# A change to a kernel

A Trainium2 kernel in raw Bass. Each change is traced through the code before it is run; then its result is given, and at the end why.

## The inputs

From the reference program:

~~~python
kernel_name = 'mk_xattn_ffn_d1_seqx_r4_7d3f17'
~~~

The reference program's inputs, by name, type and shape:

~~~text
x: float32 [2, 512, 1024]
ctx_4096: float32 [2, 1024, 1024]
L0_xattn_Wq: float32 [1024, 4096]
L0_xattn_Wk: float32 [1024, 1024]
L0_xattn_Wv: float32 [1024, 1024]
L0_xattn_Wo: float32 [4096, 1024]
L0_xattn_q_norm_w: float32 [128]
L0_xattn_k_norm_w: float32 [128]
L0_ffn_A: float32 [64, 16, 1024]
L0_ffn_B: float32 [64, 1024, 16]
L0_ffn_Wr: float32 [64, 1024]
~~~

## The kernel

This version passes the check below. Parts that the changes do not touch are left out, as marked.

~~~python
import concourse.bass as bass
from concourse import mybir
from contextlib import ExitStack
F32 = mybir.dt.float32
F32R = mybir.dt.float32r
ACT = mybir.ActivationFunctionType
ALU = mybir.AluOpType
AX = mybir.AxisListType
P = 128
NB = 2
SQ = 512
SC = 1024
SK = SC + SQ
D = 1024
# ... lines 15 to 19 left out
QT = SQ // P
KT = SK // P
CW = 512
# ... lines 23 to 33 left out
def projections(nc, x, ctx_t, w_kvq, q_norm, k_norm, ident, xt, arena_a, arena_b, loads, s_st, kd_s, v_s, q_s):
# ... lines 35 to 37 left out
    PIECE = DC * CTX_PIECE
# ... lines 39 to 52 left out
    with ExitStack() as ctx:
        def sb(name, shape, dt=F32):
            return ctx.enter_context(nc.sbuf_tensor(name, shape, dt))
        def sem(name):
            return ctx.enter_context(nc.semaphore(name))
        kvc_hi = arena_a[:, :].rearrange("p (j t) -> p j t", j=DC)
        kvc_lo = arena_b[:, :].rearrange("p (j t) -> p j t", j=DC)
        kvx_hi = sb("kvx_hi", [P, DC, SQ], F32R)
        kvx_lo = sb("kvx_lo", [P, DC, SQ], F32R)
        w_hi = sb("w_hi", [P, 2, DC, CW], F32R)
        w_lo = sb("w_lo", [P, 2, DC, CW], F32R)
        stage = sb("stage_a", [P, 2, PIECE])
# ... lines 65 to 134 left out
        def _(sp):
            def load(item, free, src):
                sp.wait_ge(s_lo, free)
                sp.dma_start(stage[:, item % 2, :].rearrange("p (j n) -> p j n", j=src.shape[1]),
                             src).then_inc(s_stage[item % 2], 16)
            with sp.Fori(0, NB) as b:
                ctx_b = ctx_t[bass.ds(b, 1), :, :].rearrange("o (j p) t -> p (o j) t", p=P)
                for i, (kind, ci, p) in enumerate(head_items):
# ... lines 143 to 147 left out
                    if i == SHARED - 1:
                        for t in range(2):
                            sp.wait_ge(s_xtr, b * 2 * QT + 2 * QT)
                            sp.dma_start(xt[:, t, :], x[bass.ds(b * SQ + t * P, P), :]).then_inc(s_x[t], 16)
                    if i == 5:
                        for t in range(2, QT):
                            sp.wait_ge(s_xtr, b * 2 * QT + 2 * QT + 2 * (t - 1))
                            sp.dma_start(xt[:, t % 2, :], x[bass.ds(b * SQ + t * P, P), :]).then_inc(s_x[t % 2], 16)
# ... lines 156 to 164 left out
            loads.key(sp, 0, 0)
            for n in range(GRP):
                loads.query(sp, 0, n)
            loads.value(sp, 0, 0)
        @block.gpsimd
        def _(pool):
            pool.sem_inc(s_lo, ITEMS)
            nc.gpsimd.memset(ident[:, :], 0.0).then_inc(s_id, 1)
            pool.wait_ge(s_id, 1)
            nc.gpsimd.affine_select(out=ident[:, :], in_=ident[:, :], compare_op=ALU.not_equal, fill=1.0, base=0,
                                    pattern=[[-1, P]], channel_multiplier=1).then_inc(s_id, 1)
            def split(item, ready, done, free, hi, lo):
                raw = stage[:, item % 2, :].rearrange("p (j n) -> p j n", j=hi.shape[1])
                pool.wait_ge(s_stage[item % 2], ready)
                pool.wait_ge(s_unit, free)
                pool.sem_inc(s_carry, 1)
# ... lines 181 to 212 left out
        def _(pe):
            pe.sem_inc(s_unit, UNITS)
            pe.sem_inc(s_xtr, 2 * QT)
            pe.sem_inc(s_tr, NORMS)
            pe.wait_ge(s_id, 2)
            def product(u, wbuf, t, rest_ready=None):
                hi, lo, cols = tokens(t)
                for j in range(DC):
                    if rest_ready is not None and j == WROWS:
                        pe.wait_ge(s_lo, rest_ready)
                    if rest_ready is not None and j in (0, WROWS, WROWS + WROWS // 2):
                        pe.wait_ge(s_flo, {0: 3, WROWS: 5, WROWS + WROWS // 2: 6}[j])
                    if rest_ready is not None and j == DC // 2:
# ... lines 226 to 229 left out
            def transposes(m, free):
                pe.wait_ge(s_elo, free)
                for h in range(HPC):
                    last = nc.tensor.transpose(ps_t[:, m % 2, h * P:(h + 1) * P],
                                               kn[:, source(m), h * P:(h + 1) * P], ident[:, :])
                last.then_inc(s_tr, 1)
            with pe.Fori(0, NB) as b:
                for u, (kind, ci, t) in enumerate(PLAN):
# ... lines 238 to 250 left out
                    if u in SPREAD_AT:
                        tt = SPREAD_AT[u]
                        for e in range(2):
# ... lines 254 to 256 left out
                            for j in range(HPC):
                                last = nc.tensor.transpose(
                                    ps_x[:, e, j * P:(j + 1) * P],
                                    xt[:, tt % 2, (e * HPC + j) * P:(e * HPC + j + 1) * P], ident[:, :])
# ... lines 261 to 292 left out
        def _(act):
            act.sem_inc(s_elo, OUTS)
            act.dma_start(wn[:, 0:1], q_norm.rearrange("(p a) -> p a", a=1)).then_inc(s_w, 16)
            act.dma_start(wn[:, 1:2], k_norm.rearrange("(p a) -> p a", a=1)).then_inc(s_w, 16)
            for i, item in enumerate(head_items[:SHARED]):
                hi, lo = split_target(*item)
                raw = stage[:, i % 2, :].rearrange("p (j n) -> p j n", j=hi.shape[1])
                act.wait_ge(s_stage[i % 2], 16 * (i // 2 + 1))
                for rows in halves(hi):
                    nc.scalar.activation(hi[:, rows, :], raw[:, rows, :], ACT.Copy).then_inc(s_fhi, 1)
            act.wait_ge(s_fhi, 2 * SHARED)
            act.sem_inc(s_hi, SHARED)
# ... lines 305 to 307 left out
            nc.scalar.activation(wqs[:, 0:1], wqs[:, 1:2], ACT.Copy, scale=wn[:, 1:2]).then_inc(s_wqs, 1)
# ... lines 309 to 316 left out
            def key_hi(m, ready, stored):
                act.wait_ge(s_tr, ready)
                act.wait_ge(s_st[m % 2], stored)
                nc.scalar.activation(e_hi[:, m % 2, :], ps_t[:, m % 2, :], ACT.Copy).then_inc(s_ehi, 1)
            def query_hi(m, ready, stored):
                act.wait_ge(s_tr, ready)
                act.wait_ge(s_st[m % 2], stored)
                nc.scalar.activation(e_hi[:, m % 2, :], ps_t[:, m % 2, :], ACT.Copy, scale=wqs[:, 0:1])\
# ... lines 325 to 335 left out
            with act.Fori(0, NB) as b:
                for u, (kind, ci, t) in enumerate(PLAN):
# ... lines 338 to 346 left out
                    if kind == "v":
# ... lines 348 to 350 left out
                        nc.scalar.activation(e_hi[:, u % 2, :], ps_u[:, u % 4, :], ACT.Copy).then_inc(s_ehi, 1)
# ... lines 352 to 354 left out
                    if u in SPREAD_AT:
                        tt = SPREAD_AT[u]
                        for e in range(2):
                            act.wait_ge(s_xtr, b * 2 * QT + 2 * QT + 2 * tt + e + 1)
                            nc.scalar.activation(
                                kvx_hi[:, e * HPC:(e + 1) * HPC, tt * P:(tt + 1) * P],
                                ps_x[:, e, :].rearrange("p (j t) -> p j t", j=HPC), ACT.Copy).then_inc(s_xhi, 1)
# ... lines 362 to 386 left out
                dst_hi, dst_lo = (q[HEADS - HPC:HEADS, bass.ds(b, 1), :, SQ - P:SQ].rearrange("h o d t -> d (h o) t")
# ... lines 388 to 390 left out
        def _(dve):
            dve.sem_inc(s_kn, NORMS)
            dve.sem_inc(s_ssum, NORMS)
            dve.sem_inc(s_xlo, 2 * QT)
            for s in range(2):
                dve.sem_inc(s_st[s], 32)
            for i, item in enumerate(head_items[:SHARED]):
                hi, lo = split_target(*item)
                raw = stage[:, i % 2, :].rearrange("p (j n) -> p j n", j=hi.shape[1])
# ... lines 400 to 404 left out
                dve.sem_inc(s_lo, 1)
# ... lines 406 to 413 left out
            def normed(u, m, slot, nth, tr_free):
                dve.wait_ge(s_sqrt, nth)
                nc.vector.reciprocal(ss[:, m % 2, 2, :], ss[:, m % 2, 1, :]).then_inc(s_rs, 1)
                dve.wait_ge(s_rs, nth)
                dve.wait_ge(s_tr, tr_free)
                nc.vector.tensor_tensor(kn[:, slot, :].rearrange("p (h d) -> p h d", h=HPC),
                                        ps_u[:, u % 4, :].rearrange("p (h d) -> p h d", h=HPC),
                                        ss[:, m % 2, 2, :].rearrange("p (h a) -> p h a", a=1).to_broadcast([P, HPC, DH]),
# ... lines 422 to 432 left out
            with dve.Fori(0, NB) as b:
                link = 0
                for u, (kind, ci, t) in enumerate(PLAN):
# ... lines 436 to 458 left out
                    if u in NORM_AT:
# ... lines 460 to 466 left out
                        dve.sem_inc(s_carry, 1)
# ... lines 468 to 473 left out
                        nc.vector.reciprocal(ln_r[:, tt % 2, 1:2], ln_r[:, tt % 2, 0:1]).then_inc(s_dv, 1)
# ... lines 475 to 491 left out
class TokenNorm:
    NE = D // CW
    def __init__(self, nc, ctx, acc, y, ident):
        def sem(name):
            return ctx.enter_context(nc.semaphore(name))
        self.nc, self.acc, self.ident = nc, acc, ident
        self.y_hi = y[:, 0:DC * SQ].rearrange("p (j t) -> p j t", j=DC)
        self.y_lo = y[:, DC * SQ:2 * DC * SQ].rearrange("p (j t) -> p j t", j=DC)
# ... lines 500 to 509 left out
    def norm_vector(self, dve, t, yn):
        nc, st, mv, r = self.nc, self.st, self.mv, self.r
        for e in range(self.NE):
            ins = nc.vector.bn_stats(st[:, e, :], self.acc[:, t, e * CW:(e + 1) * CW])
# ... lines 514 to 519 left out
        nc.vector.reciprocal(r[:, 1:2], r[:, 0:1]).then_inc(self.s_link, 1)
# ... lines 521 to 523 left out
        nc.vector.tensor_scalar(yn[:, t % 2, 0:D], self.acc[:, t, :], mv[:, 0:1], r[:, 1:2],
# ... lines 525 to 529 left out
    def spread_tensor(self, pe, t, yn, banks):
        pe.wait_ge(self.s_yn, t + 1)
        for e in range(self.NE):
            if t:
                pe.wait_ge(self.s_xlo, self.NE * (t - 1) + e + 1)
            for j in range(HPC):
                c = e * HPC + j
                last = self.nc.tensor.transpose(banks[:, e, j * P:(j + 1) * P], yn[:, t % 2, c * P:(c + 1) * P],
                                                self.ident[:, :])
            last.then_inc(self.s_xtr, 1)
    def spread_scalar(self, act, t, banks):
        n = t % QT
        for e in range(self.NE):
            act.wait_ge(self.s_xtr, self.NE * t + e + 1)
            self.nc.scalar.activation(self.y_hi[:, e * HPC:(e + 1) * HPC, n * P:(n + 1) * P],
                                      banks[:, e, :].rearrange("p (j t) -> p j t", j=HPC), ACT.Copy)\
                .then_inc(self.s_xhi, 1)
    def spread_vector(self, dve, t, banks):
        n = t % QT
        for e in range(self.NE):
            dve.wait_ge(self.s_xhi, self.NE * t + e + 1)
            rows, cols = slice(e * HPC, (e + 1) * HPC), slice(n * P, (n + 1) * P)
            self.nc.vector.tensor_tensor(self.y_lo[:, rows, cols],
                                         banks[:, e, :].rearrange("p (j t) -> p j t", j=HPC),
                                         self.y_hi[:, rows, cols].bitcast(F32), ALU.subtract).then_inc(self.s_xlo, 1)
class Loads:
    def __init__(self, nc, ctx, arena_a, arena_b, kd_s, v_s, q_s):
        def sem(name):
            return ctx.enter_context(nc.semaphore(name))
        n_kd = NB * SK
        self.k_hi = arena_a[:, 0:n_kd].rearrange("p (b t) -> p b t", b=NB)
        self.k_lo = arena_a[:, n_kd:2 * n_kd].rearrange("p (b t) -> p b t", b=NB)
        self.q_hi = arena_a[:, 2 * n_kd:].rearrange("p (n t) -> p n t", n=GRP)
        self.v_hi = arena_b[:, 0:n_kd].rearrange("p (b t d) -> p b t d", b=NB, t=KT)
        self.v_lo = arena_b[:, n_kd:2 * n_kd].rearrange("p (b t d) -> p b t d", b=NB, t=KT)
        self.q_lo = arena_b[:, 2 * n_kd:].rearrange("p (n t) -> p n t", n=GRP)
        self.kd_s, self.v_s, self.q_s = kd_s, v_s, q_s
        self.s_k = [sem("l_k0"), sem("l_k1")]
        self.s_v = [sem("l_v0"), sem("l_v1")]
        self.s_q = [sem(f"l_q{n}") for n in range(GRP)]
    def key(self, eng, g, b):
        for dst, src in zip((self.k_hi, self.k_lo), self.kd_s):
            eng.dma_start(dst[:, b, :].bitcast(F32), src[bass.ds(g, 1), b, :, :].rearrange("o d t -> d (o t)"))\
                .then_inc(self.s_k[b], 16)
    def value(self, eng, g, b):
        for dst, src in zip((self.v_hi, self.v_lo), self.v_s):
            eng.dma_start(dst[:, b, :, :].rearrange("p t d -> p (t d)").bitcast(F32),
                          src[bass.ds(g, 1), b, :, :, :].rearrange("o p t d -> p (o t d)")).then_inc(self.s_v[b], 16)
    def query(self, eng, g, n):
        for dst, src in zip((self.q_hi, self.q_lo), self.q_s):
# ... lines 580 to 586 stand in the diff
    SB = 4
    BLK = 4
    LAG_M = 12
# ... lines 590 to 596 stand in the diff
    N_WO = QT * (D // CW)
    WHALF = D // 2
    with ExitStack() as ctx:
        def sb(name, shape, dt=F32):
            return ctx.enter_context(nc.sbuf_tensor(name, shape, dt))
        def sem(name):
            return ctx.enter_context(nc.semaphore(name))
        k_hi, k_lo, q_hi, q_lo, v_hi, v_lo = loads.k_hi, loads.k_lo, loads.q_hi, loads.q_lo, loads.v_hi, loads.v_lo
        wo_hi = sb("wo_hi", [P, GRP, D], F32R)
        wo_lo = sb("wo_lo", [P, GRP, D], F32R)
        pr = sb("pr", [P, 2, 1 + BLK, SQ])
        pt_hi = sb("pt_hi", [P, 4, SQ], F32R)
        pt_lo = sb("pt_lo", [P, 3, SQ], F32R)
        o_hi = sb("o_hi", [P, GRP, SQ], F32R)
        o_lo = sb("o_lo", [P, GRP, SQ], F32R)
        oraw = hgw[:, 1, :]
        on = sb("on", [P, SQ])
        rb = sb("rb", [P, SQ])
        diag = sb("diag", [P, QT, P], F32R)
        ones = sb("ones", [P, P], F32R)
# ... lines 617 to 625 stand in the diff
        ps_s = ctx.enter_context(nc.psum_tensor("ps_s", [P, SB, CW], F32))
        ps_x = ctx.enter_context(nc.psum_tensor("ps_mx", [P, 2, CW], F32))
        ps_o = ctx.enter_context(nc.psum_tensor("ps_o", [P, SQ], F32))
        ps_m = ctx.enter_context(nc.psum_tensor("ps_m", [P, CW], F32))
        s_acc = sem("b_acc")
        s_carry = sem("b_carry")
        s_ones = sem("b_ones")
        s_whi = sem("b_whi")
        s_wlo = sem("b_wlo")
        s_wst = [sem("b_wst0"), sem("b_wst1")]
        s_mx = sem("b_mx")
        s_max = sem("b_max")
        s_nm = sem("b_nm")
        s_diag = sem("b_diag")
        s_score = sem("b_score")
        s_exp = sem("b_exp")
        s_plo = sem("b_plo")
        s_pv = sem("b_pv")
        s_blk = sem("b_blk")
# ... lines 645 to 656 stand in the diff
        s_olo = sem("b_olo")
        s_wo = sem("b_wo")
        s_add = sem("b_add")
        block = ctx.enter_context(nc.Block())
        def exists(k, y):
            return not (isinstance(k, int) and (k == 0 and y < 0 or k == KVH and y >= 0))
        def tiles(k, y):
            return k * BODY + (BODY + y + 1)
        def heads(k, n):
            return k * HB + (HB + n + 1)
        def blocks(k, m):
            return k * (3 * HB) + (3 * HB + m + 1)
        def units(k, v):
            return k * (NB * N_WO) + (NB * N_WO + v + 1)
        def at(k, s, lag):
            y = s - lag
            return y // KT if y % KT == 0 and exists(k, y) else None
        WO_SLOTS = {}
        for b in range(NB):
            for u in range(N_WO):
                raw = ((b + 1) * GRP - 1) * KT + LAG_WO + u
                WO_SLOTS[raw % BODY] = (raw // BODY, b, u)
        def wo_unit(k, s):
            if s not in WO_SLOTS:
                return None
            back, b, u = WO_SLOTS[s]
            if isinstance(k, int) and (k == 0 and back or k == KVH and not back):
                return None
            return (b * N_WO + u) - back * NB * N_WO, b, u
        def pieces_before(s):
            done = [(0 if back else 1, t, (b * N_WO + u) - back * NB * N_WO)
                    for t, (back, b, u) in WO_SLOTS.items() if t < s]
            return max(done)[2] if done else max(b * N_WO + u for back, b, u in WO_SLOTS.values() if not back) - NB * N_WO
        def sums_before(k, s):
            n = (s - LAG_SUM) // KT
            return min(n, -1) if last_units(k) else n
        LAST = max(s for s, (back, b, u) in WO_SLOTS.items() if back)
        W0 = LAST - N_WO + 1
        NORM_AT = {W0 - 14: 0, W0 - 12: 1, W0 - 10: 2, W0 - 8: 3}
        SPREAD_AT = {W0 - 13: 0, W0 - 11: 1, W0 - 9: 2, W0 - 7: 3}
        def last_units(k):
            return isinstance(k, int) and k == KVH
        def alternate(k, b):
            return last_units(k) and b == NB - 1
        def wo_bank(k, b, u):
            return ps_o[:, :] if alternate(k, b) and u % 2 else ps_m[:, :]
        def slots(k):
            return range(LAST + 1 if last_units(k) else BODY)
        def w_piece(s):
            i, off = divmod(s - 54, 4)
            return (i // 2, i % 2) if off == 0 and 0 <= i < 2 * GRP else None
        def stores_done(eng):
            for sem, count in stores:
# ... lines 710 to 719 stand in the diff
                    if exists(k, s):
                        n = s // KT
                        if s % KT == 0 and not (first and n < GRP):
                            sp.wait_ge(s_score, tiles(k, (n - GRP + 1) * KT - 1))
                            loads.query(sp, k, n)
                        if s == 1 and not first:
                            sp.wait_ge(s_score, tiles(k, GRP * KT - 1 - BODY))
                            loads.key(sp, k, 0)
                        if s == 2 and not first:
                            sp.wait_ge(s_pv, tiles(k, GRP * KT - 1 - BODY))
                            loads.value(sp, k, 0)
                        if s == LAG_S + 1:
                            sp.wait_ge(s_score, tiles(k, -1))
                            loads.key(sp, k, 1)
                        if s == LAG_V + 2:
                            sp.wait_ge(s_pv, tiles(k, -1))
                            loads.value(sp, k, 1)
                        if s in (51, 55, 63, 71):
                            h = (51, 55, 63, 71).index(s)
# ... lines 739 to 758 stand in the diff
            with sp.Fori(1, KVH) as k:
                run(k)
            run(KVH)
            sp.dma_start(hgw[:, 0, :].rearrange("p (j n) -> p j n", j=DC),
                         wr_t.rearrange("(j p) n -> p j n", p=P)).then_inc(s_wr, 16)
        @block.gpsimd
        def _(pool):
            pool.sem_inc(s_wlo, 2 * GRP)
            pool.sem_inc(s_plo, BODY)
            pool.sem_inc(s_on, HB)
            stores_done(pool)
            nc.gpsimd.memset(ones[:, :].bitcast(F32), 1.0).then_inc(s_ones, 1)
            def run(k):
                for s in slots(k):
                    y = s - LAG_S
                    if exists(k, y):
                        pool.wait_ge(s_exp, tiles(k, y))
                        pool.wait_ge(s_pv, tiles(k, y - 3))
                        nc.gpsimd.tensor_tensor(pt_lo[:, y % 3, :], pr[:, y // BLK % 2, 1 + y % BLK, :],
                                                pt_hi[:, y % 4, :].bitcast(F32), ALU.subtract).then_inc(s_plo, 1)
# ... lines 779 to 785 stand in the diff
                        h, half = w_piece(s)
                        i = 2 * h + half
                        cols = slice(half * WHALF, (half + 1) * WHALF)
                        pool.wait_ge(s_wst[h % 2], k * 32 + 16 * (h // 2 + 1))
                        pool.wait_ge(s_wo, units(k, -1))
                        pool.sem_inc(s_carry, 1)
                        nc.gpsimd.tensor_scalar(wo_hi[:, h, cols], stage[:, h % 2, cols], 1.0, 1.0, ALU.mult, ALU.mult)\
                            .then_inc(s_whi, 1)
                        pool.wait_ge(s_whi, k * (2 * GRP) + (i + 1))
                        nc.gpsimd.tensor_tensor(wo_lo[:, h, cols], stage[:, h % 2, cols],
                                                wo_hi[:, h, cols].bitcast(F32), ALU.subtract).then_inc(s_wlo, 1)
            run(0)
            with pool.Fori(1, KVH) as k:
                run(k)
            run(KVH)
        @block.tensor
        def _(pe):
            pe.sem_inc(s_mx, BODY)
            pe.sem_inc(s_score, BODY)
            pe.sem_inc(s_pv, BODY)
            pe.sem_inc(s_sum, HB)
            pe.sem_inc(s_wo, NB * N_WO)
            pe.wait_ge(s_ones, 1)
            def run(k):
                for s in slots(k):
# ... lines 811 to 817 stand in the diff
                    y = s - LAG_S
                    if exists(k, y):
                        n, j = y // KT, y % KT
                        bank = ps_s[:, j % SB, :]
                        pe.wait_ge(s_exp, tiles(k, y - SB))
                        if j == 0:
                            pe.wait_ge(s_diag, heads(k, n))
                        if j < SB:
                            nc.tensor.matmul(bank, ones[:, :], diag[:, :, :].rearrange("p i q -> p (i q)"),
                                             start=True, stop=False, skip_group_check=True)
                        b, r, ks = n % HB // GRP, n % GRP, slice(j * P, (j + 1) * P)
                        nc.tensor.matmul(bank, k_hi[:, b, ks], q_hi[:, r, :], start=False, stop=False,
                                         skip_group_check=True)
                        nc.tensor.matmul(bank, k_hi[:, b, ks], q_lo[:, r, :], start=False, stop=False,
                                         skip_group_check=True)
                        nc.tensor.matmul(bank, k_lo[:, b, ks], q_hi[:, r, :], start=False, stop=True,
                                         skip_group_check=True).then_inc(s_score, 1)
                    y = s - LAG_M
                    if exists(k, y):
                        n, e = y // KT, y % KT
                        i, c = 2 * (e // 6) + e % 2, e % 6 // 2
                        b, r = n % HB // GRP, n % GRP
                        if e == 0:
                            pe.wait_ge(loads.s_q[r], k * 64 + 32 * (n // GRP + 1))
                            if r == 0:
                                pe.wait_ge(loads.s_k[b], k * 32 + 32)
                        pe.wait_ge(s_max, tiles(k, y - 2))
                        nc.tensor.matmul(ps_x[:, i % 2, :], q_hi[:, r, i * P:(i + 1) * P],
                                         k_hi[:, b, c * CW:(c + 1) * CW], start=c == 0, stop=True,
                                         skip_group_check=True).then_inc(s_mx, 1)
                    y = s - LAG_V
                    if exists(k, y):
                        n, j = y // KT, y % KT
                        b = n % HB // GRP
                        if y % (GRP * KT) == 0:
                            pe.wait_ge(loads.s_v[b], k * 32 + (32 if y >= 0 else 0))
                        if j == 0:
                            pe.wait_ge(s_oraw, heads(k, n - 1))
                        pe.wait_ge(s_plo, tiles(k, y))
                        split_matmul(nc, ps_o[:, :], v_hi[:, b, j, :], v_lo[:, b, j, :],
                                     pt_hi[:, y % 4, :], pt_lo[:, y % 3, :], j == 0, j == KT - 1).then_inc(s_pv, 1)
                    if wo_unit(k, s):
                        v, b, u = wo_unit(k, s)
                        last_head = v // N_WO * GRP + GRP - 1
                        if u == 0:
                            pe.wait_ge(s_olo, heads(k, last_head))
                            if b == 0:
                                pe.wait_ge(s_wlo, k * (2 * GRP) + (4 * GRP if v >= 0 else 2 * GRP))
                        if alternate(k, b) and u == 1:
# ... lines 867 to 873 stand in the diff
                                                wo_hi[:, h, ws], wo_lo[:, h, ws], h == 0, h == GRP - 1)
                        last.then_inc(s_wo, 1)
                    if last_units(k) and s in SPREAD_AT:
                        norm.spread_tensor(pe, SPREAD_AT[s], stage, ps_x)
            run(0)
            with pe.Fori(1, KVH) as k:
                run(k)
            run(KVH)
        @block.scalar
# ... lines 883 to 889 stand in the diff
                for s in slots(k):
                    n = at(k, s, LAG_V + KT)
                    if n is not None:
                        act.wait_ge(s_pv, tiles(k, n * KT + KT - 1))
                        act.wait_ge(s_on, heads(k, n - 1))
                        nc.scalar.activation(oraw, ps_o[:, :], ACT.Copy).then_inc(s_oraw, 1)
                    y = s - LAG_S
                    if exists(k, y):
                        j = y % KT
                        act.wait_ge(s_score, tiles(k, y))
                        act.wait_ge(s_plo, tiles(k, y - 2 * BLK))
                        act.wait_ge(s_blk, blocks(k, y // BLK - 2))
                        nc.scalar.activation(pr[:, y // BLK % 2, 1 + y % BLK, :], ps_s[:, j % SB, :], ACT.Exp)
                        act.wait_ge(s_pv, tiles(k, y - 4))
                        nc.scalar.activation(pt_hi[:, y % 4, :], ps_s[:, j % SB, :], ACT.Exp).then_inc(s_exp, 1)
                    n = at(k, s, LAG_S + 14)
                    if n is not None:
# ... lines 907 to 917 stand in the diff
                        if h == 0:
                            act.wait_ge(s_wo, units(k, n // GRP * N_WO - 1))
                        act.wait_ge(s_on, heads(k, n))
                        nc.scalar.activation(o_hi[:, h, :], on[:, :], ACT.Copy).then_inc(s_ohi, 1)
                    if last_units(k) and s in NORM_AT:
                        norm.norm_scalar(act, NORM_AT[s])
                    if last_units(k) and s in SPREAD_AT:
                        norm.spread_scalar(act, SPREAD_AT[s], ps_x)
            run(0)
            with act.Fori(1, KVH) as k:
                run(k)
            run(KVH)
        @block.vector
        def _(dve):
            dve.sem_inc(s_max, BODY)
            dve.sem_inc(s_blk, 3 * HB)
            dve.sem_inc(s_rshi, HB)
            dve.sem_inc(s_rslo, HB)
            dve.sem_inc(s_ri, HB)
            dve.sem_inc(s_olo, HB)
            dve.sem_inc(s_add, NB * N_WO)
            dve.sem_inc(s_nm, HB)
            dve.sem_inc(s_diag, HB)
            dve.sem_inc(s_ohi, HB)
            stores_done(dve)
            def run(k):
                for s in slots(k):
                    y = s - LAG_S - 1
                    if exists(k, y) and y % BLK == BLK - 1:
                        m = y // BLK
                        here, nth = m % 2, m % 3
                        dve.wait_ge(s_exp, tiles(k, y))
                        dve.wait_ge(s_blk, blocks(k, m - 1))
                        if nth == 2:
                            dve.wait_ge(s_rslo, heads(k, m // 3 - 1))
                        dst = rsum[:, :] if nth == 2 else pr[:, 1 - here, 0, :]
                        terms = pr[:, here, (0 if nth else 1):, :].rearrange("p n q -> p q n")
                        nc.vector.tensor_reduce(dst, terms, AX.X, ALU.add).then_inc(s_blk, 1)
                    n = at(k, s, LAG_S + 15)
                    if n is not None:
                        dve.wait_ge(s_rshi, heads(k, n))
                        nc.vector.tensor_tensor(rs_lo[:, :], rsum[:, :], rs_hi[:, :].bitcast(F32), ALU.subtract)\
# ... lines 960 to 968 stand in the diff
                        dve.wait_ge(s_ohi, heads(k, n))
                        nc.vector.tensor_tensor(o_lo[:, h, :], on[:, :], o_hi[:, h, :].bitcast(F32), ALU.subtract)\
                            .then_inc(s_olo, 1)
                    y = s - LAG_M
                    if exists(k, y):
                        n, e = y // KT, y % KT
                        i, c = 2 * (e // 6) + e % 2, e % 6 // 2
                        dve.wait_ge(s_mx, tiles(k, y))
                        nc.vector.reduce_max(mx[:, n % 2, i, c:c + 1], ps_x[:, i % 2, :], AX.X).then_inc(s_max, 1)
                        if e == KT - 1:
                            dve.wait_ge(s_max, tiles(k, y))
                            nc.vector.tensor_reduce(nm[:, n % 2, :], mx[:, n % 2, :, :], AX.X, ALU.max, negate=True)\
                                .then_inc(s_nm, 1)
                            dve.wait_ge(s_nm, heads(k, n))
                            dve.wait_ge(s_score, tiles(k, (n - 1) * KT + SB - 1))
                            nc.vector.tensor_tensor(
# ... lines 985 to 990 stand in the diff
                            dve.wait_ge(s_acc, 16)
                        dve.wait_ge(s_wo, units(k, v))
                        part = acc[:, b * QT + u // 2, u % 2 * CW:(u % 2 + 1) * CW]
                        nc.vector.tensor_tensor(part, part, wo_bank(k, b, u), ALU.add).then_inc(s_add, 1)
                    if last_units(k) and s in NORM_AT:
                        if NORM_AT[s] == 0:
                            dve.wait_ge(s_wlo, KVH * (2 * GRP) + 2 * GRP)
                            dve.wait_ge(s_add, units(k, -N_WO - 1))
                        norm.norm_vector(dve, NORM_AT[s], stage)
                    if last_units(k) and s in SPREAD_AT:
                        norm.spread_vector(dve, SPREAD_AT[s], ps_x)
            run(0)
            with dve.Fori(1, KVH) as k:
                run(k)
            run(KVH)
def experts(nc, a_t, b_r, acc, ident, stage, hgw, arena_b, norm, s_wr, out):
    TOP = 8
    TAKEN = -3.0e38
    MC = KR // P
    RC = P // EXPERTS
    NE = D // CW
    NV = QT * NE
    with ExitStack() as ctx:
        def sb(name, shape, dt=F32):
            return ctx.enter_context(nc.sbuf_tensor(name, shape, dt))
        def sem(name):
            return ctx.enter_context(nc.semaphore(name))
        y_hi, y_lo = norm.y_hi, norm.y_lo
        wr_raw = hgw[:, 0, :].rearrange("p (j n) -> p j n", j=DC)
        h_hi = arena_b[:, 0:MC * SQ].rearrange("p (m t) -> p m t", m=MC)
        h_lo = arena_b[:, MC * SQ:].rearrange("p (m t) -> p m t", m=MC)
        b_hi = sb("b_hi", [P, MC, D], F32R)
# ... lines 1023 to 1028 left out
        gx = sb("gx", [P, SQ])
        hg = hgw
# ... lines 1031 to 1035 left out
        ps_h = ctx.enter_context(nc.psum_tensor("ps_h", [P, 2, SQ], F32))
        ps_y = ctx.enter_context(nc.psum_tensor("ps_y", [P, 2, CW], F32))
        ps_g = ctx.enter_context(nc.psum_tensor("ps_g", [P, SQ], F32))
# ... lines 1039 to 1072 left out
        def _(sp):
            a_view = a_t.rearrange("(j p) n -> p j n", p=P)
            for i, (b, m) in enumerate(ITEMS):
                if i >= 2:
                    sp.wait_ge(s_lo, i - 1)
                sp.dma_start(stage[:, i % 2, :].rearrange("p (j n) -> p j n", j=DC),
# ... lines 1079 to 1085 left out
        def _(pool):
            for i, (b, m) in enumerate(ITEMS):
                pool.wait_ge(s_stage[i % 2], 16 * (i // 2 + 1))
                raw = stage[:, i % 2, :]
# ... lines 1090 to 1096 left out
        def _(pe):
            for kind, b, n in STEPS:
                if kind == "t":
                    norm.spread_tensor(pe, b * QT + n, yn, ps_x)
                elif kind == "r":
                    if b == 0:
                        pe.wait_ge(s_wrlo, 1)
                    pe.wait_ge(norm.s_xlo, NE * QT * (b + 1))
# ... lines 1105 to 1110 left out
                elif kind == "s":
# ... lines 1112 to 1114 left out
                    for i in range(QT):
                        last = nc.tensor.transpose(ps_r[:, i, :], gx[0:EXPERTS, i * P:(i + 1) * P],
                                                   ident[0:EXPERTS, 0:EXPERTS])
                    last.then_inc(s_rtr, 1)
                elif kind == "h":
# ... lines 1120 to 1125 left out
                    for j in range(DC):
                        if n == 1 and j == DC - 2:
                            pe.wait_ge(s_gate, RC * (b + 1))
                            for i in range(QT):
                                last = nc.tensor.transpose(ps_g[:, i * P:(i + 1) * P], gates[:, i, :], ident[:, :])
# ... lines 1131 to 1149 left out
        def _(act):
            act.wait_ge(s_wr, 16)
            nc.scalar.activation(wr_hi[:, :, :], wr_raw, ACT.Copy).then_inc(s_wrhi, 1)
            for kind, b, n in STEPS:
                t = b * QT + n
                if kind == "n":
                    norm.norm_scalar(act, t)
                elif kind == "t":
                    if b == 1 and n == 0:
                        act.wait_ge(s_h, MC)
                    norm.spread_scalar(act, t, ps_x)
                elif kind == "r":
# ... lines 1162 to 1164 left out
                    nc.scalar.activation(gx[0:EXPERTS, :], ps_g[0:EXPERTS, :], ACT.Copy).then_inc(s_sc, 1)
# ... lines 1166 to 1170 left out
                elif kind == "h":
                    if n > 0:
                        m = n - 1
                        q = b * MC + m
                        if m == 0:
# ... lines 1176 to 1178 left out
                            nc.scalar.activation(gx[:, :], ps_g[:, :], ACT.Copy).then_inc(s_gx, 1)
# ... lines 1180 to 1182 left out
                        nc.scalar.activation(h_hi[:, m, :], hg[:, m % 2, :], ACT.Copy).then_inc(s_hhi, 1)
                        if b == 0:
                            act.wait_ge(s_b[m % 2], 16 * (m // 2 + 1))
                            nc.scalar.activation(b_hi[:, m, :], yn[:, m % 2, :], ACT.Copy)\
                                .then_inc(s_bhi, 1)
                elif kind == "y":
                    q = b * NV + n
                    act.wait_ge(s_ot, q + 1)
                    act.dma_start(out[(b * QT + n // NE) * P:(b * QT + n // NE + 1) * P,
                                      n % NE * CW:(n % NE + 1) * CW],
                                  acc[:, b * QT + n // NE, n % NE * CW:(n % NE + 1) * CW]).then_inc(s_out, 16)
            act.wait_ge(s_out, 16 * NB * NV)
        @block.vector
        def _(dve):
# ... lines 1197 to 1204 left out
            for kind, b, n in STEPS:
                t = b * QT + n
                if kind == "n":
                    if t == QT:
                        dve.wait_ge(s_blo, MC)
                    norm.norm_vector(dve, t, yn)
                elif kind == "t":
                    norm.spread_vector(dve, t, ps_x)
                elif kind == "s":
# ... lines 1214 to 1235 left out
                    link(nc.vector.reciprocal(row[:, 2, :], row[:, 1, :]))
                    link(nc.vector.tensor_scalar(row[:, 3, :], row[:, 2, :], GATE_SCALE, None, ALU.mult))
                    for r in range(RC):
                        nc.vector.tensor_tensor(gates[:, :, r * EXPERTS:(r + 1) * EXPERTS], z[:, 1, :, :],
                                                row[:, 3, :].rearrange("p (t a) -> p t a", a=1)
                                                .to_broadcast([P, QT, EXPERTS]), ALU.mult).then_inc(s_gate, 1)
                elif kind == "h":
                    if n > 0:
                        m = n - 1
                        q = b * MC + m
                        dve.wait_ge(s_h, q + 1)
                        dve.wait_ge(s_gx, b + 1)
                        if q >= 2:
                            dve.wait_ge(s_hlo, q - 1)
                        nc.vector.tensor_tensor(hg[:, m % 2, :], ps_h[:, m % 2, :], gx[:, :], ALU.mult)\
                            .then_inc(s_hg, 1)
                        dve.wait_ge(s_hhi, q + 1)
                        nc.vector.tensor_tensor(h_lo[:, m, :], hg[:, m % 2, :], h_hi[:, m, :].bitcast(F32),
                                                ALU.subtract).then_inc(s_hlo, 1)
                        if b == 0:
                            dve.wait_ge(s_bhi, m + 1)
                            nc.vector.tensor_tensor(b_lo[:, m, :], yn[:, m % 2, :],
                                                    b_hi[:, m, :].bitcast(F32), ALU.subtract).then_inc(s_blo, 1)
                elif kind == "y":
                    q = b * NV + n
                    dve.wait_ge(s_y, q + 1)
                    part = acc[:, b * QT + n // NE, n % NE * CW:(n % NE + 1) * CW]
                    nc.vector.tensor_tensor(part, part, ps_y[:, n % 2, :], ALU.add).then_inc(s_ot, 1)
def cross_attention_and_experts(nc, x, ctx_t, w_kvq, q_norm, k_norm, wo, a_t, b_r, wr_t, out):
    x_rows = x.rearrange("b s d -> (b s) d")
    out_rows = out.rearrange("b s d -> (b s) d")
# ... lines 1267 to 1274 stand in the diff
        arena_b = outer.enter_context(nc.sbuf_tensor("arena_b", [P, DC * SC], F32R))
        stage = outer.enter_context(nc.sbuf_tensor("stage", [P, 2, D], F32))
        s_st = [outer.enter_context(nc.semaphore(n)) for n in ("a_st0", "a_st1")]
        loads = Loads(nc, outer, arena_a, arena_b, kd_s, v_s, q_s)
        stores = projections(nc, x_rows, ctx_t, w_kvq, q_norm, k_norm, ident, stage, arena_a, arena_b, loads, s_st,
                             kd_s, v_s, q_s)
        with ExitStack() as ctx:
            acc = ctx.enter_context(nc.sbuf_tensor("acc", [P, NB * QT, D], F32))
# ... lines 1283 to 1289 stand in the diff
    import concourse.bacc as bacc
    from concourse.bass_utils import run_bass_kernel_spmd as run
    nc = bacc.Bacc("TRN2", target_bir_lowering=False, num_devices=1)
    g = {k: np.asarray(v) for k, v in inputs.items()}
    arrays = {
        "in_x": np.ascontiguousarray(g["x"]),
        "in_ctx_t": np.ascontiguousarray(g["ctx_4096"].transpose(0, 2, 1)),
        "in_w_kvq": np.concatenate([g["L0_xattn_Wk"], g["L0_xattn_Wv"], g["L0_xattn_Wq"]], axis=1),
        "in_q_norm": g["L0_xattn_q_norm_w"],
        "in_k_norm": g["L0_xattn_k_norm_w"],
        "in_wo": g["L0_xattn_Wo"],
        "in_a_t": np.ascontiguousarray(g["L0_ffn_A"].transpose(2, 1, 0).reshape(D, KR)),
        "in_b_r": np.ascontiguousarray(g["L0_ffn_B"].transpose(2, 0, 1).reshape(KR, D)),
        "in_wr_t": np.ascontiguousarray(g["L0_ffn_Wr"].T),
    }
    ins = [nc.dram_tensor(n, a.shape, F32, kind="ExternalInput").ap() for n, a in arrays.items()]
    out = nc.dram_tensor("out_0", (NB, SQ, D), F32, kind="ExternalOutput").ap()
    cross_attention_and_experts(nc, *ins, out)
    r = run(nc, [arrays], core_ids=[0])
    return r.results[0]["out_0"]
~~~

## The check

Each version is built for the chip and then run in the instruction-level simulator with its race detector on. The run must end, and the outputs must be finite and agree with the reference within bounds. A version can fail by a data race, a semaphore race, a deadlock, NaN or inf, wrong values, a read of memory that it has not written, or a refusal by the build. The simulator fills memory that was never written with NaN and refuses most reads of bytes that still belong to an earlier tile.

## Change 1, to the kernel above

~~~diff
--- before.py
+++ after.py
@@ -580,7 +580,7 @@
             eng.dma_start(dst[:, n % GRP, :].bitcast(F32),
                           src[bass.ds(g * GRP + n % GRP, 1), n // GRP, :, :].rearrange("o d t -> d (o t)"))\
                 .then_inc(self.s_q[n % GRP], 16)
-def attention(nc, stores, loads, wo, x, wr_t, acc, ident, stage, hgw, l_s, r_s, norm, s_wr):
+def attention(nc, stores, loads, wo, x, wr_t, acc, ident, stage, hgw, norm, s_wr):
     NBLK = SK // CW
     HB = NB * GRP
     BODY = HB * KT
@@ -590,7 +590,7 @@
     LAG_S = LAG_M + 15
     LAG_V = LAG_S + 3
     LAG_SUM = LAG_S + 16
-    LAG_RI = LAG_S + 21
+    LAG_RI = LAG_S + 16
     LAG_ON = LAG_S + 25
     LAG_OLO = LAG_S + 27
     LAG_WO = LAG_S + 28
@@ -617,9 +617,6 @@
         rsum = sb("rsum", [P, SQ])
         rs_hi = sb("rs_hi", [P, SQ], F32R)
         rs_lo = sb("rs_lo", [P, SQ], F32R)
-        lrow = sb("lrow", [1, SQ])
-        lq = sb("lq", [P, QT])
-        ri = sb("ri", [P, QT])
         mx = sb("mx", [P, 2, QT, NBLK])
         nm = sb("nm", [P, 2, QT])
         first_exp = sb("first_exp", [P, 1])
@@ -645,12 +642,7 @@
         s_rshi = sem("b_rshi")
         s_rslo = sem("b_rslo")
         s_sum = sem("b_sum")
-        s_lrow = sem("b_lrow")
-        s_d1 = sem("b_d1")
-        s_lq = sem("b_lq")
         s_ri = sem("b_ri")
-        s_d2 = sem("b_d2")
-        s_rb = sem("b_rb")
         s_oraw = sem("b_oraw")
         s_on = sem("b_on")
         s_ohi = sem("b_ohi")
@@ -710,10 +702,6 @@
                 eng.wait_ge(sem, count)
         @block.sync
         def _(sp):
-            sp.sem_inc(s_d1, 16 * HB)
-            sp.sem_inc(s_d2, 16 * HB)
-            sp.sem_inc(s_lq, 16 * HB)
-            sp.sem_inc(s_rb, 16 * HB)
             def run(k):
                 for s in slots(k):
                     first = isinstance(k, int) and k == 0
@@ -739,20 +727,6 @@
                             sp.wait_ge(s_wlo, k * (2 * GRP) + (2 * GRP + 2 * (h - 1)))
                             sp.dma_start(stage[:, h % 2, :], wo[bass.ds(k * (GRP * DH) + h * DH, DH), :])\
                                 .then_inc(s_wst[h % 2], 16)
-                    n = at(k, s, LAG_SUM + 1)
-                    if n is not None:
-                        sp.wait_ge(s_lrow, heads(k, n))
-                        sp.dma_start(l_s[:, :], lrow[:, :]).then_inc(s_d1, 16)
-                        sp.wait_ge(s_d1, 16 * heads(k, n))
-                        sp.dma_start(lq[:, :], l_s.rearrange("o (p e) -> (o p) e", e=QT)).then_inc(s_lq, 16)
-                    n = at(k, s, LAG_RI)
-                    if n is not None:
-                        sp.wait_ge(s_ri, heads(k, n))
-                        sp.wait_ge(s_rb, 16 * heads(k, n - 1))
-                        sp.dma_start(r_s.rearrange("o (p e) -> (o p) e", e=QT), ri[:, :]).then_inc(s_d2, 16)
-                        sp.wait_ge(s_d2, 16 * heads(k, n))
-                        sp.wait_ge(s_on, heads(k, n - 1))
-                        sp.dma_start(rb[:, :], r_s[0:1, :].to_broadcast([P, SQ])).then_inc(s_rb, 16)
             stores_done(sp)
             sp.dma_start(acc[:, :, :], x.rearrange("(t p) d -> p t d", p=P)).then_inc(s_acc, 16)
             run(0)
@@ -779,7 +753,7 @@
                     n = at(k, s, LAG_ON)
                     if n is not None:
                         pool.wait_ge(s_oraw, heads(k, n))
-                        pool.wait_ge(s_rb, 16 * heads(k, n))
+                        pool.wait_ge(s_ri, heads(k, n))
                         pool.wait_ge(s_olo, heads(k, n - 1))
                         nc.gpsimd.tensor_tensor(on[:, :], oraw, rb[:, :], ALU.mult).then_inc(s_on, 1)
                     if w_piece(s) and exists(k, s):
@@ -811,7 +785,7 @@
                     n = at(k, s, LAG_SUM)
                     if n is not None:
                         pe.wait_ge(s_rslo, heads(k, n))
-                        pe.wait_ge(s_lrow, heads(k, n - 1))
+                        pe.wait_ge(s_ri, heads(k, n - 1))
                         pe.wait_ge(s_add, units(k, pieces_before(s)))
                         nc.tensor.matmul(ps_m[:, :], ones[:, :], rs_hi[:, :], start=True, stop=False)
                         nc.tensor.matmul(ps_m[:, :], ones[:, :], rs_lo[:, :], start=False, stop=True).then_inc(s_sum, 1)
@@ -867,7 +841,7 @@
                             pe.wait_ge(s_oraw, heads(k, -1))
                         else:
                             pe.wait_ge(s_add, units(k, v - 1 - (1 if alternate(k, b) and u > 1 else 0)))
-                        pe.wait_ge(s_lrow, heads(k, sums_before(k, s)))
+                        pe.wait_ge(s_ri, heads(k, sums_before(k, s)))
                         qs, ws = slice(u // 2 * P, (u // 2 + 1) * P), slice(u % 2 * CW, (u % 2 + 1) * CW)
                         for h in range(GRP):
                             last = split_matmul(nc, wo_bank(k, b, u), o_hi[:, h, qs], o_lo[:, h, qs],
@@ -883,7 +857,6 @@
         def _(act):
             act.sem_inc(s_exp, BODY)
             act.sem_inc(s_oraw, HB)
-            act.sem_inc(s_lrow, HB)
             stores_done(act)
             nc.scalar.activation(first_exp[:, :], ident[:, 0:1], ACT.Exp)
             def run(k):
@@ -907,11 +880,6 @@
                         act.wait_ge(s_blk, blocks(k, 3 * n + 2))
                         act.wait_ge(s_sum, heads(k, n - 1))
                         nc.scalar.activation(rs_hi[:, :], rsum[:, :], ACT.Copy).then_inc(s_rshi, 1)
-                    n = at(k, s, LAG_SUM)
-                    if n is not None:
-                        act.wait_ge(s_sum, heads(k, n))
-                        act.wait_ge(s_d1, 16 * heads(k, n - 1))
-                        nc.scalar.activation(lrow[:, :], ps_m[0:1, :], ACT.Copy).then_inc(s_lrow, 1)
                     n = at(k, s, LAG_OLO - 1)
                     if n is not None:
                         h = n % GRP
@@ -960,9 +928,9 @@
                             .then_inc(s_rslo, 1)
                     n = at(k, s, LAG_RI)
                     if n is not None:
-                        dve.wait_ge(s_lq, 16 * heads(k, n))
-                        dve.wait_ge(s_d2, 16 * heads(k, n - 1))
-                        nc.vector.reciprocal(ri[:, :], lq[:, :]).then_inc(s_ri, 1)
+                        dve.wait_ge(s_sum, heads(k, n))
+                        dve.wait_ge(s_on, heads(k, n - 1))
+                        nc.vector.reciprocal(rb[:, 0:SQ // 2], ps_m[:, 0:SQ // 2])
                     n = at(k, s, LAG_OLO)
                     if n is not None:
                         h = n % GRP
@@ -985,6 +953,9 @@
                                 diag[:, :, :], ident[:, :].rearrange("p (a q) -> p a q", a=1).to_broadcast([P, QT, P]),
                                 nm[:, n % 2, :].rearrange("p (i a) -> p i a", a=1).to_broadcast([P, QT, P]),
                                 ALU.mult).then_inc(s_diag, 1)
+                    n = at(k, s, LAG_RI)
+                    if n is not None:
+                        nc.vector.reciprocal(rb[:, SQ // 2:], ps_m[:, SQ // 2:]).then_inc(s_ri, 1)
                     if wo_unit(k, s):
                         v, b, u = wo_unit(k, s)
                         if isinstance(k, int) and k == 0 and u == 0:
@@ -1267,8 +1238,6 @@
     kd_s = [nc.dram_tensor(n, (KVH, NB, P, SK), F32, kind="Internal").ap() for n in ("kd_hi_s", "kd_lo_s")]
     v_s = [nc.dram_tensor(n, (KVH, NB, P, KT, DH), F32, kind="Internal").ap() for n in ("v_hi_s", "v_lo_s")]
     q_s = [nc.dram_tensor(n, (HEADS, NB, P, SQ), F32, kind="Internal").ap() for n in ("q_hi_s", "q_lo_s")]
-    l_s = nc.dram_tensor("l_s", (1, SQ), F32, kind="Internal").ap()
-    r_s = nc.dram_tensor("r_s", (1, SQ), F32, kind="Internal").ap()
     with ExitStack() as outer:
         ident = outer.enter_context(nc.sbuf_tensor("ident", [P, P], F32))
         arena_a = outer.enter_context(nc.sbuf_tensor("arena_a", [P, DC * SC], F32R))
@@ -1283,7 +1252,7 @@
             hgw = ctx.enter_context(nc.sbuf_tensor("hgw", [P, 2, SQ], F32))
             norm = TokenNorm(nc, ctx, acc, arena_a, ident)
             s_wr = ctx.enter_context(nc.semaphore("c_wr"))
-            attention(nc, stores, loads, wo, x_rows, wr_t, acc, ident, stage, hgw, l_s, r_s, norm, s_wr)
+            attention(nc, stores, loads, wo, x_rows, wr_t, acc, ident, stage, hgw, norm, s_wr)
             experts(nc, a_t, b_r, acc, ident, stage, hgw, arena_b, norm, s_wr, out_rows)
 def kernel(**inputs):
     import numpy as np
~~~

### Trace

1. The hunks, in order.
 - `attention` loses the parameters `l_s` and `r_s`.
 - `LAG_RI` goes from `LAG_S + 21` to `LAG_S + 16`.
 - Buffers `lrow`, `lq`, `ri` go.
 - Semaphores `s_lrow`, `s_d1`, `s_lq`, `s_d2`, `s_rb` go.
 - The sync queue loses four `sem_inc`s and its two DMA blocks.
 - Pool waits on `s_ri` instead of `s_rb` before reading `rb`.
 - The tensor queue waits on `s_ri` instead of `s_lrow` in two places.
 - Scalar loses `sem_inc(s_lrow, HB)` and the copy into `lrow`.
 - Vector takes the reciprocal of `ps_m` straight into `rb`, in two halves with the LAG_OLO and LAG_M blocks between; only the second half increments `s_ri`.
 - The two DRAM tensors go, and the call matches.

2. Is any removed name still used? `s_lrow` was waited on by sync (removed), and twice by the tensor queue (both replaced). `s_d1` and `s_d2` were waited on by sync, scalar and vector; all those lines are removed. `s_rb` was waited on by pool (replaced) and sync (removed). `lq`, `ri` and `lrow` lose writers and readers together. The signature and the call have the same arguments. `rb` stays declared as `[P, SQ]`. No dangling name in the printed text.

3. Numbers. KT = 1536/128 = 12, QT = 4, N_WO = 8. The four stage loads at `(51, 55, 63, 71)` and `w_piece` point to GRP = 4, so HB = 8 and BODY = 96. LAG_S = 27, LAG_V = 30, LAG_SUM = LAG_RI = 43, LAG_ON = 52, LAG_OLO = 54, LAG_WO = 55. `WO_SLOTS`: b = 0 gives raw 91..98, hence slots 91..95 and 0..2 of the next body; b = 1 gives raw 139..146, slots 43..50.

4. Does `rb` get the right values? The sum is `matmul(ps_m[:, :], ones[:, :], rs_hi[:, :])` plus the `rs_lo` term. The Trainium skill gives a matmul as lhsT.T @ rhs, so with all-ones `[P, P]` every output partition holds the same column sum. The old path took row 0, inverted it and broadcast it to 128 partitions. Now each partition inverts its own copy, in columns 0:256 and 256:512, which cover SQ = 512. The value is equivalent, and no cross-partition transfer is needed.

5. Is the operand legal? One fp32 PSUM input on VectorE, fp32 SBUF output, one bank. VectorE may read PSUM with one tensor input. Legal.

6. Is `ps_m` complete when read? `dve.wait_ge(s_sum, heads(k, n))`: for k = 0, n = 0 the value is 9. Tensor pre-increments 8 and the second matmul of head 0 adds the ninth. The increment sits on that matmul, and matmuls complete in program order, so both terms have landed.

7. Can tensor overwrite `ps_m` before the second half is read? The next sum waits `s_ri` at `heads(k, n - 1)`: for n = 1, 9, reached only after head 0's second reciprocal. For n = 0, 8 is met by vector's own kept `sem_inc(s_ri, HB)`. Output units share the bank: slot 43 with k symbolic holds both sum n = 0 and unit b = 1, u = 0. `sums_before` gives (43-43)//12 = 0, so the unit waits for `s_ri` of head 0. Slot 91 gives n = 4, equally the sum of the same slot. Slot 0 gives floor(-43/12) = -4, the head summed at slot 91 of the previous body. In the last body it is capped at -1, whose sum is at slot 31. Each time the reader just before the unit is covered.

8. Conversely, can a sum overwrite an output unit not yet added? `pe.wait_ge(s_add, units(k, pieces_before(s)))` is kept. At s = 55 it names piece -1, the unit of slot 50; at s = 7 piece -9, the unit of slot 2. Vector adds these in the slot of the unit. Closed.

9. Does the wait of slot 43 deadlock? Tensor in slot 43 runs the sum, then scores, LAG_M (y = 31), LAG_V, then the unit waiting on `s_ri`. Vector in slot 43 waits `s_sum`, issues half one, then the LAG_M block waits `s_mx` for y = 31, issued by tensor ahead of the unit. Then comes half two with its increment, and only afterwards `dve.wait_ge(s_wo, ...)`. The second half stands before the wo block, so there is no cycle. The sum itself needs `s_rslo` of head n, made by vector at slot 42.

10. Does `dve.wait_ge(s_on, heads(k, n - 1))` close a circle? Pool multiplies head n-1 at slot 12(n-1)+52 = 12n+40, three slots before 12n+43. Pool there needs `s_oraw` of n-1 (scalar slot 12n+30), `s_ri` of n-1 (vector slot 12n+31) and `s_olo` of n-2 (vector slot 12n+30). All precede. Pool's `w_piece` waits at 54..82 need units finished by slot 50. Scalar's copy at 12n+41 needs `s_sum` of n-1 (12n+31). No backward dependency.

11. Is `rb` safe? Overwriting waits `s_on` of n-1, which the pool instruction reading `rb` increments. Pool reads head n after `s_ri` of n. The first half carries no increment: is it finished when the second one signals? The skill calls VectorE's queue strict FIFO and says the next op, if it is held, does not start until the pipe empties. It also warns that this DRAIN is no visibility fence for an op reading the previous op's tail. Here the reader is pool, after the completion of a later 256-column op, usually with `reduce_max` in between. In the last body, slots 19 and 31 have the halves adjacent (LAG_M exists only for s < 12), but the second half alone outlasts the 32-column tail. Scalar's `pr` write followed by the signalled `pt_hi` has the same shape.

12. Variable reuse: `n` is reassigned in LAG_OLO and LAG_M, but the second half recomputes `n = at(k, s, LAG_RI)`. The same slot triggers both halves, so `s_ri` rises once per head, 8 per body, matching `heads`.

13. Did the removed blocks protect something else? Scalar's `rs_hi` write still waits `s_sum`. Sync now reaches the final load of `hgw[:, 0, :]` earlier, since nothing in `run(KVH)` exists for s >= 0. Attention uses only `hgw[:, 1, :]` as `oraw`. Slot 31 of the last body also holds `NORM_AT` t = 1, after both halves; it touches `acc` and `stage`, not `rb` or `ps_m`.

14. Weighing: no fault found. The riskiest new access is the unsignalled first-half read of `ps_m`, with its write of `rb`, against tensor's next write and pool's read; the line `nc.vector.reciprocal(rb[:, SQ // 2:], ps_m[:, SQ // 2:]).then_inc(s_ri, 1)`, later on the same in-order engine, closes it. What remains is how the detector treats that in-order completion. The forecast is a pass.

Verdict before the run: it passes the check (chance of passing: 88 in 100).

### Result

The version passed the check. It also gave the right result on a Trainium2 chip.

## Why change 1 passed

A near version deadlocked:

~~~text
DeadlockException: Deadlock detected!
simulate(): machine quiescent with 48 timeline(s) still parked — deadlock:
  core 0 I-11161: parked on SemWait { wait: SyncWait { sync_type: semaphore, id: 172, ant_name: Some("b_wo"), wait_mode: sem_ge_imm, wait_value: Some(17), wait_reg: None }, receive_overhead_ns: 7 }
  core 0 I-13699: parked on SemWait { wait: SyncWait { sync_type: semaphore, id: 159, ant_name: Some("b_score"), wait_mode: sem_ge_reg, wait_value: None, wait_reg: Some("SP_tmp_5219") }, receive_overhead_ns: 0 }
[cut]
~~~

From that version to this one:

~~~diff
--- before.py
+++ after.py
@@ -932,7 +932,4 @@
                         dve.wait_ge(s_on, heads(k, n - 1))
                         nc.vector.reciprocal(rb[:, 0:SQ // 2], ps_m[:, 0:SQ // 2])
-                    n = at(k, s, LAG_RI + 1)
-                    if n is not None:
-                        nc.vector.reciprocal(rb[:, SQ // 2:], ps_m[:, SQ // 2:]).then_inc(s_ri, 1)
                     n = at(k, s, LAG_OLO)
                     if n is not None:
@@ -957,4 +954,7 @@
                                 nm[:, n % 2, :].rearrange("p (i a) -> p i a", a=1).to_broadcast([P, QT, P]),
                                 ALU.mult).then_inc(s_diag, 1)
+                    n = at(k, s, LAG_RI)
+                    if n is not None:
+                        nc.vector.reciprocal(rb[:, SQ // 2:], ps_m[:, SQ // 2:]).then_inc(s_ri, 1)
                     if wo_unit(k, s):
                         v, b, u = wo_unit(k, s)
~~~

The easiest place to break was the order inside one slot of the vector queue. Slots 91 (43 + 4·12) and 43 each hold both a sum and an output unit on `ps_m`. There the tensor queue runs the sum, then holds the unit on `pe.wait_ge(s_ri, heads(k, sums_before(k, s)))`. At k = 0, slot 91, that is head 4, value 8 + 4 + 1 = 13. Only the second reciprocal raises `s_ri` past the 8 of `sem_inc(s_ri, HB)`, so the vector queue must issue it before `dve.wait_ge(s_wo, units(k, v))`. Here it does: the block under `at(k, s, LAG_RI)` stands just above `if wo_unit(k, s):`, and of the vector waits that stand before it in the slot, `s_sum` and `s_mx` are met by matmuls ahead of the unit, and `s_exp`, `s_blk` and `s_on` by work of earlier slots.

The near version used `LAG_RI + 1`, so head 4's second half came in slot 92. In slot 91 the vector queue waited for unit 0, value 0·16 + 16 + 0 + 1 = 17, while the tensor queue held that unit for `s_ri` 13. The message's `b_wo` wait of 17 fits this wait, an immediate from `run(0)`. The other immediates on `s_wo` there come to 16 or to later units. The `b_score` wait is likely a sync-queue load stalled downstream. The tensor side of the cycle is not printed in the cut message.

The rule, that a queue stuck at a wait never issues what follows, comes from the code's order and the message.

The trace in hindsight. The forecast was right, and step 9 decided it: "The second half stands before the wo block, so there is no cycle." That is the exact point on which the near version deadlocked; the step used slot 43, and slot 91 of `run(0)` is where the near version first stopped.

One step is false in a number. Step 12 says `s_ri` rises "8 per body"; that holds for the middle bodies only. `run(0)` gives 5 (slots 43, 55, 67, 79, 91) and `run(KVH)` gives 3 (slots 7, 19, 31). Once per head still holds, so the match with `heads` stands.

GRP = 4 in step 3 was inferred from the stage loads. The result settles the detector doubt of step 14, about the unsignalled first half of step 11; the chip run also gave right values with the unsignalled first half.

To carry over. When a PSUM read is split and its signalling half is moved along a queue, check every slot where another queue waits on that signal before producing what this queue waits for next, and confirm the signal is issued ahead of that wait.
